# A change to a kernel

A Trainium2 kernel in Tile for eight cores. Each change is traced through the code before it is run; then its result is given, and at the end why.

## The inputs

From the reference program:

~~~python
kernel_name = 'mk_seq_postln_d1_jaxref_r4_fa5f1f'
~~~

The reference program's inputs, by name, type and shape, before any split over the cores:

~~~text
L0_attn_x: bfloat16 [8, 1024, 256]
L0_attn_Wq: bfloat16 [256, 256]
L0_attn_bq: bfloat16 [256]
L0_attn_Wdown: bfloat16 [256, 64]
L0_attn_bdown: bfloat16 [64]
L0_attn_Wup: bfloat16 [64, 512]
L0_attn_bup: bfloat16 [512]
L0_attn_Wout: bfloat16 [256, 256]
L0_attn_bout: bfloat16 [256]
L0_ffn_w_router: bfloat16 [256]
L0_ffn_W1: bfloat16 [256, 1024]
L0_ffn_b1: bfloat16 [1024]
L0_ffn_W2: bfloat16 [1024, 256]
L0_ffn_b2: bfloat16 [256]
~~~

## The kernel

This version passes the check below.

~~~python
import numpy as np
import concourse.bass as bass
import concourse.tile as tile
from concourse import mybir
from concourse.replica_groups import get_cc_xor_peer_info
F32 = mybir.dt.float32
BF16 = mybir.dt.bfloat16
ALU = mybir.AluOpType
ACTF = mybir.ActivationFunctionType
AX = mybir.AxisListType
ENG = mybir.EngineType
NB = 8
D = 256
H = 16
F = 1024
GROUPS = ((0, 1, 2), (3, 4, 5), (6, 7))
def input_shard_spec():
    return {"L0_attn_x": (None, ("core_a", "core_b", "hbm"), None)}
def kernel(tc, ins, outs):
    nc = tc.nc
    x = ins["L0_attn_x"]
    out = outs[0]
    from contextlib import ExitStack
    with ExitStack() as es:
        es.enter_context(tc.manual_schedule(engines={ENG.PE, ENG.Activation, ENG.DVE, ENG.Pool, ENG.SP}))
        const = es.enter_context(tc.tile_pool(name="const", bufs=1))
        work = es.enter_context(tc.tile_pool(name="work", bufs=2))
        keep = es.enter_context(tc.tile_pool(name="keep", bufs=1))
        small = es.enter_context(tc.tile_pool(name="small", bufs=4))
        ps = es.enter_context(tc.tile_pool(name="ps", bufs=1, space=bass.MemoryType.PSUM))
        x_sb = keep.tile([128, NB, D], BF16, name="x_sb")
        x1 = keep.tile([128, NB, D], BF16, name="x1")
        x1t = keep.tile([128, 2, NB * 128], BF16, name="x1t")
        score = keep.tile([128, NB], F32, name="score")
        sig = keep.tile([128, NB], F32, name="sig")
        wsel = keep.tile([128, NB], F32, name="wsel")
        srow = keep.tile([1, NB, 128], F32, name="srow")
        sgat = [keep.tile([1, 8, 128], F32, name=f"sgat{b}") for b in range(NB)]
        zout = keep.tile([128, NB, D], BF16, name="zout")
        land = [keep.tile([128, 8, D], BF16, name=f"land{b}") for b in range(NB)]
        wdown = const.tile([128, 2, 64], BF16, name="wdown")
        wup = const.tile([64, 512], BF16, name="wup")
        wq = const.tile([128, 2, D], BF16, name="wq")
        wout = const.tile([128, 2, D], BF16, name="wout")
        rows = const.tile([1, 6, 512], BF16, name="rows")
        bdown = const.tile([64, 1], BF16, name="bdown")
        wr_b = const.tile([128, D], BF16, name="wr_b")
        wr_c = const.tile([128, 2], BF16, name="wr_c")
        w1 = const.tile([128, 2, F], BF16, name="w1")
        w2 = const.tile([128, 8, D], BF16, name="w2")
        b1c = const.tile([128, 8], BF16, name="b1c")
        nc.sync.dma_start(out=wdown[:], in_=ins["L0_attn_Wdown"][:, :].rearrange("(k p) c -> p k c", p=128))
        nc.scalar.dma_start(out=wup[:], in_=ins["L0_attn_Wup"][:, :])
        nc.sync.dma_start(out=x_sb[:, 0:1, :], in_=x[0:1, :, :].rearrange("b t d -> t b d"))
        nc.scalar.dma_start(out=wq[:], in_=ins["L0_attn_Wq"][:, :].rearrange("(k p) c -> p k c", p=128))
        nc.sync.dma_start(out=bdown[:], in_=ins["L0_attn_bdown"][:].unsqueeze(1))
        nc.sync.dma_start(out=rows[0:1, 1, :], in_=ins["L0_attn_bup"][:].unsqueeze(0))
        nc.scalar.dma_start(out=rows[0:1, 0, 0:D], in_=ins["L0_attn_bq"][:].unsqueeze(0))
        nc.sync.dma_start(out=x_sb[:, 1:8, :], in_=x[1:8, :, :].rearrange("b t d -> t b d"))
        nc.sync.dma_start(out=wout[:], in_=ins["L0_attn_Wout"][:, :].rearrange("(k p) c -> p k c", p=128))
        nc.sync.dma_start(out=wr_b[:], in_=ins["L0_ffn_w_router"][:].unsqueeze(0).to_broadcast([128, D]))
        nc.sync.dma_start(out=rows[0:1, 2, 0:D], in_=ins["L0_attn_bout"][:].unsqueeze(0))
        nc.sync.dma_start(out=wr_c[:], in_=ins["L0_ffn_w_router"][:].rearrange("(k p) -> p k", p=128),
                          allow_slow_non_contiguous=True)
        nc.sync.dma_start(out=w1[:], in_=ins["L0_ffn_W1"][:, :].rearrange("(k p) c -> p k c", p=128))
        nc.sync.dma_start(out=b1c[:], in_=ins["L0_ffn_b1"][:].rearrange("(k p) -> p k", p=128),
                          allow_slow_non_contiguous=True)
        nc.sync.dma_start(out=w2[:], in_=ins["L0_ffn_W2"][:, :].rearrange("(k p) c -> p k c", p=128))
        nc.sync.dma_start(out=rows[0:1, 3, 0:D], in_=ins["L0_ffn_b2"][:].unsqueeze(0))
        ident = const.tile([128, 128], BF16, name="ident")
        nc.gpsimd.memset(ident[:], 0.0)
        nc.gpsimd.affine_select(out=ident[:], in_=ident[:], pattern=[[-1, 128]], compare_op=ALU.not_equal,
                                fill=1.0, base=0, channel_multiplier=1)
        e0 = const.tile([128, 128], BF16, name="e0")
        nc.gpsimd.memset(e0[:], 0.0)
        nc.gpsimd.memset(e0[0:1, :], 1.0)
        bias_all = const.tile([128, 4, 192], BF16, name="bias_all")
        nc.gpsimd.memset(bias_all[:], 0.0)
        identf = const.tile([128, 128], F32, name="identf")
        mhalf = const.tile([128, 1], F32, name="mhalf")
        nc.gpsimd.memset(mhalf[:], -0.5)
        jst = const.tile([128, 32], BF16, name="jst")
        tall = const.tile([128, 1920], BF16, name="tall")
        tie = const.tile([128, 1024], BF16, name="tie")
        sw = const.tile([128, 1], F32, name="sw")
        wall = const.tile([128, 2, 4, 192], BF16, name="wall")
        wdt = const.tile([64, 2, 128], BF16, name="wdt")
        wox = const.tile([128, 2, 258], BF16, name="wox")
        wlo = const.tile([128, 2, 2], BF16, name="wlo")
        acc = const.tile([128, 2, 2], F32, name="acc")
        junk = const.tile([128, D], F32, name="junk")
        xw = const.tile([128, 2, 258], BF16, name="xw")
        boutx = const.tile([128, 258], BF16, name="boutx")
        boutlo = const.tile([128, 2], BF16, name="boutlo")
        bacc = const.tile([1, 2], F32, name="bacc")
        b2x = const.tile([128, D], BF16, name="b2x")
        b1f = const.tile([128, 8], F32, name="b1f")
        with nc.allow_low_precision("0/1 sums"):
            nc.vector.tensor_reduce(out=jst[:], in_=ident[:].rearrange("p (i m) -> p m i", i=4), axis=AX.X, op=ALU.add)
        tbank = ps.tile([128, 4, 2, 128], BF16, name="tbank", tag="t")
        turn = [0]
        def tps():
            turn[0] += 1
            return tbank[:, turn[0] % 4]
        T = [dict() for _ in range(NB)]
        warm = const.tile([128, 512], BF16, name="warm")
        nc.vector.memset(warm[:], 0.0)
        warm_ps = ps.tile([128, 512], F32, name="warm_ps", tag="h", bufs=2)
        for _ in range(7):
            nc.tensor.matmul(warm_ps[:], warm[:, 0:128], warm[:], start=True, stop=True)
        def a1(b):
            t = T[b]
            xt_ps = tps()
            for k in range(2):
                nc.tensor.transpose(xt_ps[:, k, :], x_sb[:, b, 128 * k:128 * k + 128], ident[:])
            t["xt"] = xt = work.tile([128, 2, 128], BF16, name="xt", bufs=4)
            nc.scalar.copy(out=xt[:], in_=xt_ps)
        wdt_ps = tps()
        for k in range(2):
            nc.tensor.transpose(wdt_ps[0:64, k, :], wdown[:, k, :], ident[:])
        nc.vector.tensor_copy(out=wdt[:], in_=wdt_ps[0:64, :, :])
        a1(0)
        bps = ps.tile([128, 512], F32, name="bps", tag="y")
        for k in range(2):
            cps = ps.tile([128, 512], F32, name="cps", tag="h", bufs=2)
            nc.tensor.matmul(cps[:], wdt[:, k, :], wup[:], start=True, stop=True)
            src = cps[:].rearrange("p (g two d) -> p g two d", two=2, d=16)
            nc.vector.tensor_copy(
                out=wall[:, k, :, 64:128].rearrange("p q (g d) -> p q g d", d=4),
                in_=src[:, :, 0, :].rearrange("p g (q d) -> p q g d", d=4))
            nc.scalar.copy(
                out=wall[:, k, :, 128:192].rearrange("p q (g d) -> p q g d", d=16),
                in_=src[:, :, 1, :].rearrange("p (q g) d -> p q g d", g=4))
            nc.vector.tensor_copy(
                out=wall[:, k, :, 0:64].rearrange("p q (h d) -> p q h d", d=4),
                in_=wq[:, k, :].rearrange("p (h q d) -> p q h d", q=4, d=4))
        nc.tensor.matmul(bps[0:1, :], bdown[:], wup[:], start=True, stop=False)
        nc.tensor.matmul(bps[0:1, :], e0[0:1, 0:1], rows[0:1, 1, :], start=False, stop=True)
        bsrc = bps[0:1, :].rearrange("p (g two d) -> p g two d", two=2, d=16)
        nc.vector.tensor_copy(out=bias_all[0:1, :, 0:64].rearrange("p q (h d) -> p q h d", d=4),
                              in_=rows[0:1, 0, 0:D].rearrange("p (h q d) -> p q h d", q=4, d=4))
        nc.vector.tensor_copy(out=bias_all[0:1, :, 64:128].rearrange("p q (g d) -> p q g d", d=4),
                              in_=bsrc[:, :, 0, :].rearrange("p g (q d) -> p q g d", d=4))
        nc.scalar.copy(out=bias_all[0:1, :, 128:192].rearrange("p q (g d) -> p q g d", d=16),
                       in_=bsrc[:, :, 1, :].rearrange("p (q g) d -> p q g d", g=4))
        def late_constants():
            nc.gpsimd.tensor_copy(out=identf[:], in_=ident[:])
            nc.gpsimd.memset(xw[:], 0.0)
            for k in range(2):
                nc.gpsimd.tensor_copy(out=xw[:, k, 128 * k:128 * k + 128], in_=ident[:])
                nc.gpsimd.tensor_copy(out=xw[:, k, 256:257], in_=wr_c[:, k:k + 1])
                nc.gpsimd.memset(xw[:, k, 257:258], 1.0)
            nc.gpsimd.memset(boutx[:], 0.0)
            nc.gpsimd.memset(boutlo[:], 0.0)
            for k in range(2):
                nc.gpsimd.tensor_copy(out=wox[:, k, 0:256], in_=wout[:, k, :])
                nc.vector.scalar_tensor_tensor(out=junk[:], in0=wout[:, k, :], scalar=1.0, in1=wr_b[:],
                                               op0=ALU.mult, op1=ALU.mult, accum_out=acc[:, k, 0:1])
                nc.vector.tensor_reduce(out=acc[:, k, 1:2], in_=wout[:, k, :], axis=AX.X, op=ALU.add)
            nc.vector.tensor_copy(out=wox[:, :, 256:258], in_=acc[:])
            nc.vector.tensor_tensor(out=wlo[:], in0=acc[:], in1=wox[:, :, 256:258], op=ALU.subtract)
            nc.vector.tensor_reduce(out=sw[:], in_=wr_b[:], axis=AX.X, op=ALU.add)
            nc.gpsimd.tensor_copy(out=boutx[0:1, 0:256], in_=rows[0:1, 2, 0:D])
            nc.vector.scalar_tensor_tensor(out=junk[0:1, :], in0=rows[0:1, 2, 0:D], scalar=1.0, in1=wr_b[0:1, :],
                                           op0=ALU.mult, op1=ALU.mult, accum_out=bacc[:, 0:1])
            nc.vector.tensor_reduce(out=bacc[:, 1:2], in_=rows[0:1, 2, 0:D], axis=AX.X, op=ALU.add)
            nc.vector.tensor_copy(out=boutx[0:1, 256:258], in_=bacc[:])
            nc.vector.tensor_tensor(out=boutlo[0:1, :], in0=bacc[:], in1=boutx[0:1, 256:258], op=ALU.subtract)
            nc.gpsimd.memset(b2x[:], 0.0)
            nc.gpsimd.tensor_copy(out=b2x[0:1, :], in_=rows[0:1, 3, 0:D])
            nc.gpsimd.tensor_copy(out=b1f[:], in_=b1c[:])
        def tie_constant(step):
            if step == 0:
                nc.gpsimd.memset(tall[:], 0.0)
            elif step == 1:
                nc.gpsimd.affine_select(out=tall[:], in_=tall[:], pattern=[[1, 1920]], compare_op=ALU.is_ge,
                                        fill=-1e-30, base=-896, channel_multiplier=-1)
            else:
                pid = nc.gpsimd.partition_id()
                nc.gpsimd.tensor_copy(out=tie[:], in_=tall[:, bass.ds(896 - pid * 128, 1024)])
        cc = es.enter_context(tc.collective(
            replica_groups=[list(range(8))],
            shared_outs=[t[:] for t in sgat] + [t[:] for t in land], sems=16))
        GP = 14
        def a2(b):
            t = T[b]
            xt = t["xt"]
            qkv = ps.tile([128, 4, 256], F32, name="qkv", tag="qkv")
            for k in range(2):
                for i in range(4):
                    for q in range(4):
                        nc.tensor.matmul(qkv[32 * q:32 * q + 32, i, 0:192], xt[:, k, 32 * i:32 * i + 32],
                                         wall[:, k, q, :], start=(k == 0 and i % 2 == 0), stop=False, skip_group_check=True)
            for half in range(2):
                for q in range(4):
                    nc.tensor.matmul(qkv[32 * q:32 * q + 32, 2 * half:2 * half + 2, 0:192], e0[:, 0:32],
                                     bias_all[:, q, :].unsqueeze(1).to_broadcast([128, 2, 192]),
                                     start=False, stop=True, skip_group_check=True)
            t["qkvs"] = qkvs = work.tile([128, 3, 4, 64], BF16, name="qkvs", bufs=3)
            nc.scalar.copy(out=qkvs[:].rearrange("p s i c -> p i s c"),
                           in_=qkv[:, :, 0:192].rearrange("p i (s c) -> p i s c", s=3))
        def a3(b):
            t = T[b]
            qkvs = t["qkvs"]
            t["v2"] = v2 = work.tile([128, 256, 2], BF16, name="v2", bufs=4)
            nc.gpsimd.tensor_copy(out=v2[:], in_=qkvs[:, 2].rearrange("p i c -> p (i c)").unsqueeze(2)
                                  .to_broadcast([128, 256, 2]))
        def b1_(b):
            t = T[b]
            qkvs = t["qkvs"]
            t["pqk"] = pqk = work.tile([128, 4, 16, 16, 4], BF16, name="pqk")
            q_ = qkvs[:, 0].rearrange("p i (h d) -> p (i h) d", d=4)
            k_ = qkvs[:, 1].rearrange("p i (g d) -> p i g d", d=4)
            for eng, g0, g1 in ((nc.gpsimd, GP, 16), (nc.vector, 0, GP)):
                n = g1 - g0
                if n == 0:
                    continue
                eng.tensor_tensor(
                    out=pqk[:, :, :, g0:g1, :],
                    in0=q_.rearrange("p (i h) d -> p i h d", i=4).unsqueeze(3).to_broadcast([128, 4, 16, n, 4]),
                    in1=k_[:, :, g0:g1, :].unsqueeze(2).to_broadcast([128, 4, 16, n, 4]), op=ALU.mult)
        def b2_(b):
            t = T[b]
            pqk = t["pqk"]
            t["s"] = s_ps = ps.tile([128, 2, 256], F32, name="s_ps", tag="s")
            pq = pqk[:].rearrange("p i h g d -> p i (h g) d")
            for j in range(4):
                for i in range(4):
                    nc.tensor.matmul(s_ps[32 * i:32 * i + 32, 0, :], jst[:], pq[:, i, :, j],
                                     start=(j == 0), stop=(j == 3), skip_group_check=True)
            for j in range(4):
                for q in range(4):
                    nc.tensor.matmul(s_ps[32 * q:32 * q + 32, 1, :].rearrange("p (i g h) -> p i h g", g=4, i=4), jst[:],
                                     pqk[:, :, :, 4 * q:4 * q + 4, j],
                                     start=(j == 0), stop=False, skip_group_check=True)
        def c1(b):
            t = T[b]
            t["nmax"] = nmax = small.tile([128, 16], BF16, name="nmax")
            nc.vector.tensor_reduce(out=nmax[:], in_=t["s"][:, 0, :].rearrange("p (h g) -> p h g", g=16),
                                    axis=AX.X, op=ALU.max, negate=True)
        def c2(b):
            t = T[b]
            s_ps = t["s"]
            for i in range(4):
                for q in range(4):
                    nc.tensor.matmul(
                        s_ps[32 * q:32 * q + 32, 1, 64 * i:64 * i + 64].rearrange("p (g h) -> p g h", g=4),
                        ident[:, 32 * i:32 * i + 32], t["nmax"][:].unsqueeze(1).to_broadcast([128, 4, 16]),
                        start=False, stop=True, skip_group_check=True)
            t["e"] = e = work.tile([128, 4, 4, 16], BF16, name="e", bufs=3)
            nc.scalar.activation(out=e[:].rearrange("p i g h -> p (i g h)"), in_=s_ps[:, 1, :], func=ACTF.Exp, scale=0.25)
        def d1(b):
            t = T[b]
            t["pa"] = pa = work.tile([128, 16, 16, 16], BF16, name="pa")
            ev = t["e"][:].rearrange("p i g h -> p (i g) h")
            vv = t["v2"][:]
            for eng, a0, a1_ in ((nc.gpsimd, GP, 16), (nc.vector, 0, GP)):
                n = a1_ - a0
                if n == 0:
                    continue
                eng.tensor_tensor(
                    out=pa[:, a0:a1_].rearrange("p a d h -> p (a d) h").rearrange("p a (h u) -> p a h u", u=2),
                    in0=ev[:, a0:a1_].unsqueeze(2).to_broadcast([128, n, 16, 16]),
                    in1=vv[:, 16 * a0:16 * a1_, :].unsqueeze(2).to_broadcast([128, 16 * n, 8, 2]), op=ALU.mult)
        def d2(b):
            t = T[b]
            t["o"] = o_ps = ps.tile([128, 272], F32, name="o_ps", tag="o")
            for j in range(4):
                for i in range(4):
                    nc.tensor.matmul(o_ps[32 * i:32 * i + 32, 256:272], jst[:], t["e"][:, i, j, :],
                                     start=(j == 0), stop=(j == 3), skip_group_check=True)
            for j in range(4):
                for i in range(4):
                    nc.tensor.matmul(o_ps[32 * i:32 * i + 32, 0:256], jst[:],
                                     t["pa"][:, 4 * i + j].rearrange("p d h -> p (d h)"),
                                     start=(j == 0), stop=(j == 3), skip_group_check=True)
        def e1(b):
            t = T[b]
            o_ps = t["o"]
            rs = small.tile([128, 16], F32, name="rs")
            nc.vector.reciprocal(out=rs[:], in_=o_ps[:, 256:272])
            t["on"] = on = work.tile([128, 256], BF16, name="on")
            nc.vector.tensor_tensor(out=on[:].rearrange("p (h d) -> p d h", d=16),
                                    in0=o_ps[:, 0:256].rearrange("p (d h) -> p d h", h=16),
                                    in1=rs[:].unsqueeze(1).to_broadcast([128, 16, 16]), op=ALU.mult)
        def e2(b):
            t = T[b]
            ot_ps = tps()
            for k in range(2):
                nc.tensor.transpose(ot_ps[:, k, :], t["on"][:, 128 * k:128 * k + 128], ident[:])
            t["ot"] = ot = work.tile([128, 2, 128], BF16, name="ot")
            nc.scalar.copy(out=ot[:], in_=ot_ps)
        def e3(b):
            t = T[b]
            ot = t["ot"]
            t["y"] = y = ps.tile([128, 512], F32, name="y", tag="y")
            nc.tensor.matmul(y[:, 0:258], e0[:], boutx[:], start=True, stop=False, skip_group_check=True)
            nc.tensor.matmul(y[:, 256:258], e0[:], boutlo[:], start=False, stop=False, skip_group_check=True)
            for k in range(2):
                nc.tensor.matmul(y[:, 0:258], t["xt"][:, k, :], xw[:, k, :], start=False, stop=False,
                                 skip_group_check=True)
            for k in range(2):
                nc.tensor.matmul(y[:, 0:258], ot[:, k, :], wox[:, k, :], start=False, stop=False,
                                 skip_group_check=True)
                nc.tensor.matmul(y[:, 256:258], ot[:, k, :], wlo[:, k, :], start=False, stop=(k == 1),
                                 skip_group_check=True)
        def f1(b):
            t = T[b]
            y = t["y"]
            t["nm"] = nm = small.tile([128, 1], F32, name="nm")
            nc.vector.tensor_scalar(out=nm[:], in0=y[:, 257:258], scalar1=-1.0 / D, scalar2=None, op0=ALU.mult)
            t["t1"] = t1 = small.tile([128, 1], F32, name="t1")
            nc.vector.scalar_tensor_tensor(out=t1[:], in0=nm[:], scalar=sw[:], in1=y[:, 256:257],
                                           op0=ALU.mult, op1=ALU.add)
            sq = work.tile([128, D], BF16, name="sq")
            t["var"] = var = small.tile([128, 1], F32, name="var")
            nc.scalar.activation(out=sq[:], in_=y[:, 0:D], func=ACTF.Square, bias=nm[:], accum_out=var[:])
        def f2(b):
            t = T[b]
            y = t["y"]
            rstd = small.tile([128, 1], F32, name="rstd")
            nc.gpsimd.tensor_scalar(out=rstd[:], in0=t["var"][:], scalar1=1.0 / D, scalar2=1e-5, op0=ALU.mult, op1=ALU.add)
            nc.gpsimd.tensor_tensor(out=rstd[:], in0=rstd[:], in1=mhalf[:], op=ALU.pow)
            nmr = small.tile([128, 1], F32, name="nmr")
            nc.gpsimd.tensor_tensor(out=nmr[:], in0=t["nm"][:], in1=rstd[:], op=ALU.mult)
            nc.gpsimd.tensor_tensor(out=score[:, b:b + 1], in0=t["t1"][:], in1=rstd[:], op=ALU.mult)
            nc.scalar.activation(out=x1[:, b, :], in_=y[:, 0:D], func=ACTF.Identity, bias=nmr[:], scale=rstd[:])
        def f3(b):
            sr_ps = T[b]["y"][0:1, 384:512]
            nc.tensor.matmul(sr_ps, score[:, b:b + 1], identf[:], start=True, stop=True, skip_group_check=True)
            nc.scalar.copy(out=srow[:, b, :], in_=sr_ps)
            cc.remote_dma_broadcast_einops(sgat[b][:], srow[:, b, :], remote_sem=cc.sems[b], repeat="R p f -> S p R f")
        def g1(b):
            xt1_ps = tps()
            for k in range(2):
                nc.tensor.transpose(xt1_ps[:, k, :], x1[:, b, 128 * k:128 * k + 128], ident[:])
            nc.scalar.copy(out=x1t[:, :, 128 * b:128 * b + 128], in_=xt1_ps)
            th = small.tile([128, 1], F32, name="th")
            nc.scalar.activation(out=th[:], in_=score[:, b:b + 1], func=ACTF.Tanh, scale=0.5)
            nc.gpsimd.tensor_scalar(out=sig[:, b:b + 1], in0=th[:], scalar1=0.25, scalar2=0.25, op0=ALU.mult, op1=ALU.add)
        def r0(b):
            t = T[b]
            cc.wait_inc(cc.sems[b], 16, acquire=[sgat[b][:]])
            t["sall"] = sall = work.tile([128, 1024], F32, name="sall")
            nc.sync.dma_start(out=sall[:], in_=sgat[b][:].rearrange("p r f -> p (r f)").unsqueeze(1).to_broadcast([1, 128, 1024]))
        def r1(b):
            t = T[b]
            cmpj = work.tile([128, 1024], BF16, name="cmpj")
            rank = small.tile([128, 1], F32, name="rank")
            nc.vector.scalar_tensor_tensor(out=cmpj[:], in0=t["sall"][:], scalar=score[:, b:b + 1], in1=tie[:],
                                           op0=ALU.subtract, op1=ALU.is_gt, accum_out=rank[:])
            nc.vector.scalar_tensor_tensor(out=wsel[:, b:b + 1], in0=rank[:], scalar=511.5, in1=sig[:, b:b + 1],
                                           op0=ALU.is_lt, op1=ALU.mult)
        HT = {}
        def w1_(group, fbs):
            n = 128 * len(group)
            c0 = 128 * group[0]
            if group not in HT:
                HT[group] = work.tile([128, 8, 512], BF16, name="ht", bufs=3)
            ht = HT[group]
            for fb in fbs:
                h_ps = ps.tile([128, 512], F32, name="h_ps", tag="h", bufs=2)
                for k in range(2):
                    nc.tensor.matmul(h_ps[:, 0:n], w1[:, k, 128 * fb:128 * fb + 128], x1t[:, k, c0:c0 + n],
                                     start=(k == 0), stop=(k == 1))
                nc.scalar.activation(out=ht[:, fb, 0:n], in_=h_ps[:, 0:n], func=ACTF.Gelu_apprx_tanh,
                                     bias=b1f[:, fb:fb + 1])
        def w2_(group, gi):
            b = group[gi]
            ht = HT[group]
            p = ps.tile([128, 512], F32, name="p", tag="h", bufs=2)
            nc.tensor.matmul(p[:, 0:D], e0[:], b2x[:], start=True, stop=False)
            for fb in range(8):
                nc.tensor.matmul(p[:, 0:D], ht[:, fb, 128 * gi:128 * gi + 128], w2[:, fb, :],
                                 start=False, stop=(fb == 7))
            T[b]["p"] = p
        def z1(b):
            t = T[b]
            t["z"] = z = work.tile([128, D], F32, name="z")
            zs = small.tile([128, 1], F32, name="zs")
            nc.vector.scalar_tensor_tensor(out=z[:], in0=t["p"][:, 0:D], scalar=wsel[:, b:b + 1], in1=x1[:, b, :],
                                           op0=ALU.mult, op1=ALU.add, accum_out=zs[:])
            t["nm2"] = nm = small.tile([128, 1], F32, name="nm2")
            nc.vector.tensor_scalar(out=nm[:], in0=zs[:], scalar1=-1.0 / D, scalar2=None, op0=ALU.mult)
            sq2 = work.tile([128, D], BF16, name="sq2")
            t["var2"] = var2 = small.tile([128, 1], F32, name="var2")
            nc.scalar.activation(out=sq2[:], in_=z[:], func=ACTF.Square, bias=nm[:], accum_out=var2[:])
        def z2(b):
            t = T[b]
            rstd2 = small.tile([128, 1], F32, name="rstd2")
            nc.gpsimd.tensor_scalar(out=rstd2[:], in0=t["var2"][:], scalar1=1.0 / D, scalar2=0.25e-5, op0=ALU.mult, op1=ALU.add)
            nc.gpsimd.tensor_tensor(out=rstd2[:], in0=rstd2[:], in1=mhalf[:], op=ALU.pow)
            nc.vector.tensor_scalar(out=zout[:, b, :], in0=t["z"][:], scalar1=t["nm2"][:], scalar2=rstd2[:],
                                    op0=ALU.add, op1=ALU.mult)
        def send(tiles):
            for arm in tc.SwitchCoreId([ENG.Pool, ENG.SP], n=128):
                rank = arm.logical % 8
                if rank == 0:
                    for b in tiles:
                        nc.sync.dma_start(out=out[b, 0:128, :], in_=zout[:, b, :])
                else:
                    info = get_cc_xor_peer_info(arm.logical, rank)
                    for b in tiles:
                        cc.remote_dma(land[b][:, rank, :], zout[:, b, :], remote_sem=cc.sems[8 + b],
                                      pid=info.peer_pid, routing_id=info.peer_routing_id,
                                      dma_engine_mask=info.peer_dma_mask)
        def recv(tiles):
            for arm in tc.SwitchCoreId([ENG.Pool, ENG.SP], n=128):
                rank = arm.logical % 8
                if rank == 0:
                    total = 0
                    for r in range(1, 8):
                        total += bin(get_cc_xor_peer_info(arm.logical + r, r).peer_dma_mask).count("1")
                    for b in tiles:
                        cc.wait_inc(cc.sems[8 + b], total, acquire=[land[b][:]])
                        nc.sync.dma_start(out=out[b, 128:1024, :].rearrange("(r p) d -> p r d", p=128),
                                          in_=land[b][:, 1:8, :])
        def ok(b):
            return 0 <= b < NB
        G0, G1, G2 = GROUPS
        a2(0)
        for t in range(NB):
            if t == 6:
                w1_(G0, (0, 1))
            if t == 7:
                w2_(G0, 0)
            if ok(t - 2):
                e3(t - 2)
            if ok(t + 1):
                a1(t + 1)
            b1_(t)
            if t == 0:
                a3(0)
                late_constants()
            if t in (1, 2, 3):
                tie_constant(t - 1)
            if ok(t - 2):
                f1(t - 2)
            if ok(t + 1):
                a2(t + 1)
            if t == 6:
                w1_(G0, (2, 3))
            b2_(t)
            if t == 6:
                w1_(G0, (4, 5, 6, 7))
            if t == 7:
                z1(0)
                w2_(G0, 1)
            if ok(t - 1):
                d1(t - 1)
                d2(t - 1)
            if ok(t - 2):
                f2(t - 2)
            if ok(t + 1):
                a3(t + 1)
            c1(t)
            c2(t)
            if t == 7:
                z2(0)
                z1(1)
                w2_(G0, 2)
            if ok(t - 4):
                r1(t - 4)
            if ok(t - 2):
                f3(t - 2)
                g1(t - 2)
            if ok(t - 1):
                e1(t - 1)
                e2(t - 1)
            if ok(t - 3):
                r0(t - 3)
        e3(6)
        w1_(G1, (0, 1))
        f1(6)
        d1(7)
        z2(1)
        z1(2)
        w1_(G1, (2, 3, 4))
        d2(7)
        f2(6)
        z2(2)
        send((0, 1, 2))
        f3(6)
        g1(6)
        e1(7)
        e2(7)
        r1(4)
        r0(5)
        w1_(G1, (5, 6, 7))
        e3(7)
        f1(7)
        w2_(G1, 0)
        r1(5)
        f2(7)
        z1(3)
        f3(7)
        g1(7)
        w2_(G1, 1)
        z2(3)
        z1(4)
        r0(6)
        w1_(G2, (0, 1, 2, 3))
        w2_(G1, 2)
        z2(4)
        z1(5)
        w1_(G2, (4, 5, 6, 7))
        r1(6)
        z2(5)
        send((3, 4, 5))
        r0(7)
        w2_(G2, 0)
        r1(7)
        z1(6)
        w2_(G2, 1)
        z2(6)
        z1(7)
        send((6,))
        recv((0, 1, 2, 3, 4, 5))
        z2(7)
        send((7,))
        recv((6, 7))
~~~

## The check

Each version is built for the chip and then run in the instruction-level simulator with its race detector on. The run must end, and the outputs must be finite and agree with the reference within bounds. A version can fail by a data race, a semaphore race, a deadlock, NaN or inf, wrong values, a read of memory that it has not written, or a refusal by the build. The simulator fills memory that was never written with NaN and refuses most reads of bytes that still belong to an earlier tile. Tile gives a tile its slot at its first write; tiles of one tag take their slots in the order in which the code first writes them, while other ready work may be reordered; a deadlock over slots is found when the kernel is built.

## Change 1, to the kernel above

~~~diff
--- before.py
+++ after.py
@@ -13,7 +13,7 @@
 D = 256
 H = 16
 F = 1024
-GROUPS = ((0, 1, 2), (3, 4, 5), (6, 7))
+GROUPS = ((0, 1, 2, 3), (4, 5, 6, 7))
 def input_shard_spec():
     return {"L0_attn_x": (None, ("core_a", "core_b", "hbm"), None)}
 def kernel(tc, ins, outs):
@@ -35,7 +35,8 @@
         sig = keep.tile([128, NB], F32, name="sig")
         wsel = keep.tile([128, NB], F32, name="wsel")
         srow = keep.tile([1, NB, 128], F32, name="srow")
-        sgat = [keep.tile([1, 8, 128], F32, name=f"sgat{b}") for b in range(NB)]
+        sgall = keep.tile([NB, 8, 128], F32, name="sgall")
+        sgat = [sgall[b:b + 1] for b in range(NB)]
         zout = keep.tile([128, NB, D], BF16, name="zout")
         land = [keep.tile([128, 8, D], BF16, name=f"land{b}") for b in range(NB)]
         wdown = const.tile([128, 2, 64], BF16, name="wdown")
@@ -55,7 +56,11 @@
         nc.scalar.dma_start(out=wq[:], in_=ins["L0_attn_Wq"][:, :].rearrange("(k p) c -> p k c", p=128))
         nc.sync.dma_start(out=bdown[:], in_=ins["L0_attn_bdown"][:].unsqueeze(1))
         nc.sync.dma_start(out=rows[0:1, 1, :], in_=ins["L0_attn_bup"][:].unsqueeze(0))
-        nc.scalar.dma_start(out=rows[0:1, 0, 0:D], in_=ins["L0_attn_bq"][:].unsqueeze(0))
+        nc.sync.dma_start(out=rows[0:1, 0, 0:D], in_=ins["L0_attn_bq"][:].unsqueeze(0))
+        warm = const.tile([128, 512], BF16, name="warm")
+        nc.vector.memset(warm[:], 0.0)
+        wact = const.tile([128, 1], F32, name="wact")
+        nc.scalar.activation(out=wact[:], in_=warm[:, 0:1], func=ACTF.Exp)
         nc.sync.dma_start(out=x_sb[:, 1:8, :], in_=x[1:8, :, :].rearrange("b t d -> t b d"))
         nc.sync.dma_start(out=wout[:], in_=ins["L0_attn_Wout"][:, :].rearrange("(k p) c -> p k c", p=128))
         nc.sync.dma_start(out=wr_b[:], in_=ins["L0_ffn_w_router"][:].unsqueeze(0).to_broadcast([128, D]))
@@ -103,10 +108,8 @@
             turn[0] += 1
             return tbank[:, turn[0] % 4]
         T = [dict() for _ in range(NB)]
-        warm = const.tile([128, 512], BF16, name="warm")
-        nc.vector.memset(warm[:], 0.0)
         warm_ps = ps.tile([128, 512], F32, name="warm_ps", tag="h", bufs=2)
-        for _ in range(7):
+        for _ in range(5):
             nc.tensor.matmul(warm_ps[:], warm[:, 0:128], warm[:], start=True, stop=True)
         def a1(b):
             t = T[b]
@@ -120,6 +123,12 @@
             nc.tensor.transpose(wdt_ps[0:64, k, :], wdown[:, k, :], ident[:])
         nc.vector.tensor_copy(out=wdt[:], in_=wdt_ps[0:64, :, :])
         a1(0)
+        for k in range(2):
+            nc.vector.tensor_copy(
+                out=wall[:, k, :, 0:64].rearrange("p q (h d) -> p q h d", d=4),
+                in_=wq[:, k, :].rearrange("p (h q d) -> p q h d", q=4, d=4))
+        nc.vector.tensor_copy(out=bias_all[0:1, :, 0:64].rearrange("p q (h d) -> p q h d", d=4),
+                              in_=rows[0:1, 0, 0:D].rearrange("p (h q d) -> p q h d", q=4, d=4))
         bps = ps.tile([128, 512], F32, name="bps", tag="y")
         for k in range(2):
             cps = ps.tile([128, 512], F32, name="cps", tag="h", bufs=2)
@@ -131,44 +140,43 @@
             nc.scalar.copy(
                 out=wall[:, k, :, 128:192].rearrange("p q (g d) -> p q g d", d=16),
                 in_=src[:, :, 1, :].rearrange("p (q g) d -> p q g d", g=4))
-            nc.vector.tensor_copy(
-                out=wall[:, k, :, 0:64].rearrange("p q (h d) -> p q h d", d=4),
-                in_=wq[:, k, :].rearrange("p (h q d) -> p q h d", q=4, d=4))
         nc.tensor.matmul(bps[0:1, :], bdown[:], wup[:], start=True, stop=False)
         nc.tensor.matmul(bps[0:1, :], e0[0:1, 0:1], rows[0:1, 1, :], start=False, stop=True)
         bsrc = bps[0:1, :].rearrange("p (g two d) -> p g two d", two=2, d=16)
-        nc.vector.tensor_copy(out=bias_all[0:1, :, 0:64].rearrange("p q (h d) -> p q h d", d=4),
-                              in_=rows[0:1, 0, 0:D].rearrange("p (h q d) -> p q h d", q=4, d=4))
         nc.vector.tensor_copy(out=bias_all[0:1, :, 64:128].rearrange("p q (g d) -> p q g d", d=4),
                               in_=bsrc[:, :, 0, :].rearrange("p g (q d) -> p q g d", d=4))
         nc.scalar.copy(out=bias_all[0:1, :, 128:192].rearrange("p q (g d) -> p q g d", d=16),
                        in_=bsrc[:, :, 1, :].rearrange("p (q g) d -> p q g d", g=4))
-        def late_constants():
-            nc.gpsimd.tensor_copy(out=identf[:], in_=ident[:])
-            nc.gpsimd.memset(xw[:], 0.0)
+        def late_pool(step):
+            if step == 0:
+                nc.gpsimd.memset(xw[:], 0.0)
+                for k in range(2):
+                    nc.gpsimd.tensor_copy(out=xw[:, k, 128 * k:128 * k + 128], in_=ident[:])
+                    nc.gpsimd.tensor_copy(out=xw[:, k, 256:257], in_=wr_c[:, k:k + 1])
+                    nc.gpsimd.memset(xw[:, k, 257:258], 1.0)
+            else:
+                nc.gpsimd.memset(boutx[:], 0.0)
+                nc.gpsimd.memset(boutlo[:], 0.0)
+                for k in range(2):
+                    nc.gpsimd.tensor_copy(out=wox[:, k, 0:256], in_=wout[:, k, :])
+                nc.gpsimd.tensor_copy(out=boutx[0:1, 0:256], in_=rows[0:1, 2, 0:D])
+                nc.gpsimd.tensor_copy(out=identf[:], in_=ident[:])
+                nc.gpsimd.memset(b2x[:], 0.0)
+                nc.gpsimd.tensor_copy(out=b2x[0:1, :], in_=rows[0:1, 3, 0:D])
+                nc.gpsimd.tensor_copy(out=b1f[:], in_=b1c[:])
+        def late_dve():
             for k in range(2):
-                nc.gpsimd.tensor_copy(out=xw[:, k, 128 * k:128 * k + 128], in_=ident[:])
-                nc.gpsimd.tensor_copy(out=xw[:, k, 256:257], in_=wr_c[:, k:k + 1])
-                nc.gpsimd.memset(xw[:, k, 257:258], 1.0)
-            nc.gpsimd.memset(boutx[:], 0.0)
-            nc.gpsimd.memset(boutlo[:], 0.0)
-            for k in range(2):
-                nc.gpsimd.tensor_copy(out=wox[:, k, 0:256], in_=wout[:, k, :])
                 nc.vector.scalar_tensor_tensor(out=junk[:], in0=wout[:, k, :], scalar=1.0, in1=wr_b[:],
                                                op0=ALU.mult, op1=ALU.mult, accum_out=acc[:, k, 0:1])
                 nc.vector.tensor_reduce(out=acc[:, k, 1:2], in_=wout[:, k, :], axis=AX.X, op=ALU.add)
-            nc.vector.tensor_copy(out=wox[:, :, 256:258], in_=acc[:])
-            nc.vector.tensor_tensor(out=wlo[:], in0=acc[:], in1=wox[:, :, 256:258], op=ALU.subtract)
-            nc.vector.tensor_reduce(out=sw[:], in_=wr_b[:], axis=AX.X, op=ALU.add)
-            nc.gpsimd.tensor_copy(out=boutx[0:1, 0:256], in_=rows[0:1, 2, 0:D])
             nc.vector.scalar_tensor_tensor(out=junk[0:1, :], in0=rows[0:1, 2, 0:D], scalar=1.0, in1=wr_b[0:1, :],
                                            op0=ALU.mult, op1=ALU.mult, accum_out=bacc[:, 0:1])
+            nc.vector.tensor_copy(out=wox[:, :, 256:258], in_=acc[:])
             nc.vector.tensor_reduce(out=bacc[:, 1:2], in_=rows[0:1, 2, 0:D], axis=AX.X, op=ALU.add)
+            nc.vector.tensor_tensor(out=wlo[:], in0=acc[:], in1=wox[:, :, 256:258], op=ALU.subtract)
             nc.vector.tensor_copy(out=boutx[0:1, 256:258], in_=bacc[:])
+            nc.vector.tensor_reduce(out=sw[:], in_=wr_b[:], axis=AX.X, op=ALU.add)
             nc.vector.tensor_tensor(out=boutlo[0:1, :], in0=bacc[:], in1=boutx[0:1, 256:258], op=ALU.subtract)
-            nc.gpsimd.memset(b2x[:], 0.0)
-            nc.gpsimd.tensor_copy(out=b2x[0:1, :], in_=rows[0:1, 3, 0:D])
-            nc.gpsimd.tensor_copy(out=b1f[:], in_=b1c[:])
         def tie_constant(step):
             if step == 0:
                 nc.gpsimd.memset(tall[:], 0.0)
@@ -180,45 +188,55 @@
                 nc.gpsimd.tensor_copy(out=tie[:], in_=tall[:, bass.ds(896 - pid * 128, 1024)])
         cc = es.enter_context(tc.collective(
             replica_groups=[list(range(8))],
-            shared_outs=[t[:] for t in sgat] + [t[:] for t in land], sems=16))
+            shared_outs=[sgall[:]] + [t[:] for t in land], sems=16))
         GP = 14
-        def a2(b):
+        def a2(b, split=False):
             t = T[b]
             xt = t["xt"]
             qkv = ps.tile([128, 4, 256], F32, name="qkv", tag="qkv")
-            for k in range(2):
-                for i in range(4):
-                    for q in range(4):
-                        nc.tensor.matmul(qkv[32 * q:32 * q + 32, i, 0:192], xt[:, k, 32 * i:32 * i + 32],
-                                         wall[:, k, q, :], start=(k == 0 and i % 2 == 0), stop=False, skip_group_check=True)
+            t["qkvs"] = qkvs = work.tile([128, 3, 4, 64], BF16, name="qkvs", bufs=3)
+            def evict(i0, i1, s0, s1):
+                nc.scalar.copy(out=qkvs[:, s0:s1, i0:i1, :].rearrange("p s i c -> p i s c"),
+                               in_=qkv[:, i0:i1, 64 * s0:64 * s1].rearrange("p i (s c) -> p i s c", s=s1 - s0))
             for half in range(2):
+                for k in range(2):
+                    for i in (2 * half, 2 * half + 1):
+                        for q in range(4):
+                            nc.tensor.matmul(qkv[32 * q:32 * q + 32, i, 0:192], xt[:, k, 32 * i:32 * i + 32],
+                                             wall[:, k, q, :], start=(k == 0 and i % 2 == 0), stop=False,
+                                             skip_group_check=True)
                 for q in range(4):
                     nc.tensor.matmul(qkv[32 * q:32 * q + 32, 2 * half:2 * half + 2, 0:192], e0[:, 0:32],
                                      bias_all[:, q, :].unsqueeze(1).to_broadcast([128, 2, 192]),
                                      start=False, stop=True, skip_group_check=True)
-            t["qkvs"] = qkvs = work.tile([128, 3, 4, 64], BF16, name="qkvs", bufs=3)
-            nc.scalar.copy(out=qkvs[:].rearrange("p s i c -> p i s c"),
-                           in_=qkv[:, :, 0:192].rearrange("p i (s c) -> p i s c", s=3))
+                if split:
+                    evict(2 * half, 2 * half + 2, 0, 2)
+            if split:
+                evict(0, 4, 2, 3)
+            else:
+                evict(0, 4, 0, 3)
         def a3(b):
             t = T[b]
             qkvs = t["qkvs"]
             t["v2"] = v2 = work.tile([128, 256, 2], BF16, name="v2", bufs=4)
             nc.gpsimd.tensor_copy(out=v2[:], in_=qkvs[:, 2].rearrange("p i c -> p (i c)").unsqueeze(2)
                                   .to_broadcast([128, 256, 2]))
-        def b1_(b):
+        def b1_(b, split=False):
             t = T[b]
             qkvs = t["qkvs"]
             t["pqk"] = pqk = work.tile([128, 4, 16, 16, 4], BF16, name="pqk")
-            q_ = qkvs[:, 0].rearrange("p i (h d) -> p (i h) d", d=4)
+            q_ = qkvs[:, 0].rearrange("p i (h d) -> p i h d", d=4)
             k_ = qkvs[:, 1].rearrange("p i (g d) -> p i g d", d=4)
-            for eng, g0, g1 in ((nc.gpsimd, GP, 16), (nc.vector, 0, GP)):
-                n = g1 - g0
-                if n == 0:
-                    continue
+            if split:
+                parts = ((nc.vector, 0, 2, 0, 16), (nc.vector, 2, 4, 0, 16))
+            else:
+                parts = ((nc.gpsimd, 0, 4, GP, 16), (nc.vector, 0, 4, 0, GP))
+            for eng, i0, i1, g0, g1 in parts:
+                n, m = g1 - g0, i1 - i0
                 eng.tensor_tensor(
-                    out=pqk[:, :, :, g0:g1, :],
-                    in0=q_.rearrange("p (i h) d -> p i h d", i=4).unsqueeze(3).to_broadcast([128, 4, 16, n, 4]),
-                    in1=k_[:, :, g0:g1, :].unsqueeze(2).to_broadcast([128, 4, 16, n, 4]), op=ALU.mult)
+                    out=pqk[:, i0:i1, :, g0:g1, :],
+                    in0=q_[:, i0:i1].unsqueeze(3).to_broadcast([128, m, 16, n, 4]),
+                    in1=k_[:, i0:i1, g0:g1, :].unsqueeze(2).to_broadcast([128, m, 16, n, 4]), op=ALU.mult)
         def b2_(b):
             t = T[b]
             pqk = t["pqk"]
@@ -329,7 +347,7 @@
             sr_ps = T[b]["y"][0:1, 384:512]
             nc.tensor.matmul(sr_ps, score[:, b:b + 1], identf[:], start=True, stop=True, skip_group_check=True)
             nc.scalar.copy(out=srow[:, b, :], in_=sr_ps)
-            cc.remote_dma_broadcast_einops(sgat[b][:], srow[:, b, :], remote_sem=cc.sems[b], repeat="R p f -> S p R f")
+            cc.remote_dma_broadcast_einops(sgat[b], srow[:, b, :], remote_sem=cc.sems[b], repeat="R p f -> S p R f")
         def g1(b):
             xt1_ps = tps()
             for k in range(2):
@@ -340,9 +358,9 @@
             nc.gpsimd.tensor_scalar(out=sig[:, b:b + 1], in0=th[:], scalar1=0.25, scalar2=0.25, op0=ALU.mult, op1=ALU.add)
         def r0(b):
             t = T[b]
-            cc.wait_inc(cc.sems[b], 16, acquire=[sgat[b][:]])
-            t["sall"] = sall = work.tile([128, 1024], F32, name="sall")
-            nc.sync.dma_start(out=sall[:], in_=sgat[b][:].rearrange("p r f -> p (r f)").unsqueeze(1).to_broadcast([1, 128, 1024]))
+            cc.wait_inc(cc.sems[b], 16, acquire=[sgat[b]])
+            t["sall"] = sall = work.tile([128, 1024], F32, name="sall", bufs=6)
+            nc.sync.dma_start(out=sall[:], in_=sgat[b].rearrange("p r f -> p (r f)").unsqueeze(1).to_broadcast([1, 128, 1024]))
         def r1(b):
             t = T[b]
             cmpj = work.tile([128, 1024], BF16, name="cmpj")
@@ -356,7 +374,7 @@
             n = 128 * len(group)
             c0 = 128 * group[0]
             if group not in HT:
-                HT[group] = work.tile([128, 8, 512], BF16, name="ht", bufs=3)
+                HT[group] = work.tile([128, 8, 512], BF16, name="ht", bufs=2)
             ht = HT[group]
             for fb in fbs:
                 h_ps = ps.tile([128, 512], F32, name="h_ps", tag="h", bufs=2)
@@ -417,105 +435,120 @@
                                           in_=land[b][:, 1:8, :])
         def ok(b):
             return 0 <= b < NB
-        G0, G1, G2 = GROUPS
-        a2(0)
+        G0, G1 = GROUPS
+        a2(0, split=True)
+        a1(1)
         for t in range(NB):
-            if t == 6:
-                w1_(G0, (0, 1))
-            if t == 7:
-                w2_(G0, 0)
+            if ok(t - 2):
+                d2(t - 2)
+            if ok(t - 1):
+                c2(t - 1)
+            b1_(t, split=(t == 0))
+            if t == 0:
+                a3(0)
+                late_pool(0)
+            if ok(t - 2):
+                e1(t - 2)
+            if ok(t - 3):
+                f2(t - 3)
+            if ok(t + 1):
+                a2(t + 1)
+            b2_(t)
+            if ok(t - 2):
+                e2(t - 2)
+            if ok(t + 2):
+                a1(t + 2)
+            if ok(t - 1):
+                d1(t - 1)
+            if ok(t + 1):
+                a3(t + 1)
+            if t == 0:
+                late_pool(1)
+            if t in (1, 2, 3):
+                tie_constant(t - 1)
+            if ok(t - 3):
+                f3(t - 3)
+                g1(t - 3)
+            if t == 1:
+                late_dve()
             if ok(t - 2):
                 e3(t - 2)
-            if ok(t + 1):
-                a1(t + 1)
-            b1_(t)
-            if t == 0:
-                a3(0)
-                late_constants()
-            if t in (1, 2, 3):
-                tie_constant(t - 1)
+            c1(t)
             if ok(t - 2):
                 f1(t - 2)
-            if ok(t + 1):
-                a2(t + 1)
-            if t == 6:
-                w1_(G0, (2, 3))
-            b2_(t)
-            if t == 6:
-                w1_(G0, (4, 5, 6, 7))
-            if t == 7:
-                z1(0)
-                w2_(G0, 1)
-            if ok(t - 1):
-                d1(t - 1)
-                d2(t - 1)
-            if ok(t - 2):
-                f2(t - 2)
-            if ok(t + 1):
-                a3(t + 1)
-            c1(t)
-            c2(t)
-            if t == 7:
-                z2(0)
-                z1(1)
-                w2_(G0, 2)
-            if ok(t - 4):
-                r1(t - 4)
-            if ok(t - 2):
-                f3(t - 2)
-                g1(t - 2)
-            if ok(t - 1):
-                e1(t - 1)
-                e2(t - 1)
-            if ok(t - 3):
-                r0(t - 3)
+            if ok(t - 5):
+                r0(t - 5)
+        d2(6)
+        c2(7)
+        e1(6)
+        f2(5)
+        w1_(G0, (0,))
+        d1(7)
+        e2(6)
+        w1_(G0, (1,))
+        f3(5)
+        g1(5)
         e3(6)
-        w1_(G1, (0, 1))
         f1(6)
-        d1(7)
-        z2(1)
-        z1(2)
-        w1_(G1, (2, 3, 4))
+        w1_(G0, (2, 3))
         d2(7)
+        r0(3)
         f2(6)
-        z2(2)
-        send((0, 1, 2))
+        e1(7)
+        e2(7)
+        w1_(G0, (4,))
         f3(6)
         g1(6)
-        e1(7)
-        e2(7)
-        r1(4)
-        r0(5)
-        w1_(G1, (5, 6, 7))
         e3(7)
         f1(7)
-        w2_(G1, 0)
-        r1(5)
+        w1_(G0, (5, 6, 7))
         f2(7)
-        z1(3)
+        r1(0)
+        r0(4)
         f3(7)
         g1(7)
+        w2_(G0, 0)
+        z1(0)
+        r1(1)
+        r1(2)
+        r0(5)
+        z2(0)
+        w2_(G0, 1)
+        z1(1)
+        r1(3)
+        z2(1)
+        w1_(G1, (0, 1))
+        w2_(G0, 2)
+        z1(2)
+        z2(2)
+        w1_(G1, (2, 3))
+        w2_(G0, 3)
+        z1(3)
+        r0(6)
+        z2(3)
+        send((0, 1))
+        w1_(G1, (4, 5))
+        r1(4)
+        r0(7)
+        send((2, 3))
+        w1_(G1, (6, 7))
+        r1(5)
+        recv((0, 1, 2, 3))
+        w2_(G1, 0)
+        r1(6)
+        z1(4)
         w2_(G1, 1)
-        z2(3)
-        z1(4)
-        r0(6)
-        w1_(G2, (0, 1, 2, 3))
-        w2_(G1, 2)
+        r1(7)
         z2(4)
         z1(5)
-        w1_(G2, (4, 5, 6, 7))
-        r1(6)
+        w2_(G1, 2)
         z2(5)
-        send((3, 4, 5))
-        r0(7)
-        w2_(G2, 0)
-        r1(7)
         z1(6)
-        w2_(G2, 1)
+        send((4, 5))
+        w2_(G1, 3)
         z2(6)
         z1(7)
         send((6,))
-        recv((0, 1, 2, 3, 4, 5))
         z2(7)
         send((7,))
-        recv((6, 7))
+        recv((4, 5, 6, 7))
~~~

### Trace

1. Inventory, in diff order.
 - `GROUPS` becomes two groups of four; `w1_` then runs with n = 512.
 - Eight `sgat` tiles become partitions 0–7 of one `sgall` [8, 8, 128] F32.
 - The `bq` load moves to the SP queue; `warm` and its memset move up; `wact` and an early Exp are added; warm-up matmuls drop from 7 to 5.
 - The q columns of `wall` and `bias_all` are written earlier.
 - `late_constants` splits into `late_pool(0/1)` and `late_dve`.
 - `shared_outs` holds `sgall[:]`.
 - `a2` goes half by half, with optional split evictions; `b1_` gets a split over i.
 - `sall` gets bufs=6, `ht` bufs=2.
 - The main loop and tail are reordered; `a1` now runs two blocks ahead, `c2`, `d2`, `e1`, `e2` come one trip later, and `f2`, `f3`, `g1` trail `e3` by one trip.

2. Space. `sgat` took 8 × 4096 B per partition and `sgall` takes 4096 B, so 28 KiB is freed. `sall` grows by 4 × 4096 B = 16 KiB, and `ht` shrinks by 8192 B. The net is 20 KiB less. PSUM: t 1, h 2, y 1, qkv 2 (4·256·4 = 4096 B), s 1, o 1, which is 8 banks, unchanged.

3. Does `a2` by halves break accumulation? i = 0,1 fill bytes 0–2047 (first bank) and i = 2,3 fill the second. `start=(k == 0 and i % 2 == 0)` fires once per bank and quadrant, at i = 0 and i = 2. i = 1 finds clear bits and overwrites; k = 1 and the bias matmuls add. The first eviction reads `qkv[:, 0:2, 0:128]` in one bank while the PE moves to the other. The three split evictions cover s 0–1 for both halves and then s = 2, so all of `qkvs` is written before `a3(0)`. That is sound.

4. `b1_` split: two DVE parts over i 0–2 and 2–4, g 0–16, cover all of `pqk`. The unsplit form covers g 14–16 on Pool and 0–14 on DVE. Shapes [128, m, 16, n, 4] agree on both inputs.

5. Constants. `warm` is memset on DVE before the ACT Exp reads `warm[:, 0:1]`. Outside `late_dve` itself, the first reader of `xw`, `wox`, `wlo`, `boutx`, `boutlo` is `e3(0)` at t = 2; `late_pool` runs at t = 0 and `late_dve` at t = 1. `late_dve` reads `acc` and `bacc` only after their writes, and the `boutx` memset precedes both partial writes. `identf` is first read in `f3(0)` at t = 3, and `tie` in `r1(0)` in the tail. Each name has an earlier writer.

6. Rotating tiles of the attention part.
 - s (1 slot): `b2_(t)` writes, `c1(t)` reads, `c2(t)` ends it on trip t+1 ahead of `b2_(t+1)`.
 - o (1 slot): `d2(t-2)`, then `e1(t-2)` on the same trip.
 - pa (2): `d1(t-1)` on trip t, `d2(t-1)` on trip t+1.
 - v2 (4): written on trip b−1, read on trip b+1.
 - y (1): `e3(b)` on trip b+2, but `f2(b)` and `f3(b)` on trip b+3, before `e3(b+1)`.
 None of these needs a slot ahead of its release in text order.

7. xt (`bufs=4`, untouched by the diff). The writer is `nc.scalar.copy(out=xt[:], in_=xt_ps)` in `a1`. The last reader is in `e3`: `nc.tensor.matmul(y[:, 0:258], t["xt"][:, k, :], xw[:, k, :], ...)`. Block order: `a1(0)` and `a1(1)` before the loop, `a1(2)` at t = 0, `a1(3)` at t = 1. The four slots are then full, and `e3(0)` has not been written yet. At t = 2, `a1(4)` stands above `e3(0)`. Can it still proceed?

8. Trip t = 2. The ACT copy of `a1(4)` waits for the PE matmuls of `e3(0)`. On the PE ahead of `e3(0)` are `d2(0)`, `c2(1)`, `a2(3)`, `b2_(2)`, `e2(0)` and the transposes of `a1(4)`. Their ACT inputs are queued before the `a1(4)` copy, including the `ot(0)` copy. `e3(0)` takes the y slot from `bps`, whose readers are long past. No `f3` exists yet. So the PE reaches `e3(0)`, and the copy is released; the wait goes forward in text order but closes no cycle.

9. Trip t = 3. `a1(5)`: its ACT copy needs the slot of xt(1), whose last reader is `e3(1)`, later on the same trip. `e3(1)` writes a new y in the single y slot, so y(0) must be released. The last reader of y(0) is `nc.scalar.copy(out=srow[:, b, :], in_=sr_ps)` in `f3(0)`, with `sr_ps = T[b]["y"][0:1, 384:512]`. In text order on trip 3 the calls are `e2(1)`, `a1(5)`, `d1(2)`, `a3(4)`, `tie_constant(2)`, `f3(0)`, `g1(0)`, `e3(1)`. The `srow` copy is on ACT behind the `a1(5)` copy.

10. The cycle: ACT copy `a1(5)` → PE `e3(1)` (xt slot) → ACT `srow` copy of `f3(0)` (y slot) → ACT copy `a1(5)` (queue position). The Trainium skill's PSUM page states that ScalarE's queue is strict FIFO, so the third edge cannot be skipped at run time. Could the scheduler swap the two ACT copies? `manual_schedule(engines={ENG.PE, ENG.Activation, ...})` names ACT and PE, so their written order stands.

11. A second edge on the same trip: `g1(0)`'s transposes go to `tbank`, one bank, which the `a1(5)` copy reads. If same-bank pairs of two engines are ordered, `g1(0)` waits for that copy and `e3(1)` stands behind `g1(0)` on the PE. This closes the same loop without y.

12. Does the version before have this? There `a1(t+1)` takes the slot of xt(t−3), read by `e3(t-3)` on trip t−1. It was already past, so the old distance had a trip to spare. The new distance is `a1(t+2)` against `e3(t-2)`: five live blocks in four slots.

13. Remaining places. `sall` with 6 slots: at most blocks 0–3 are live before `r1(0)`, and later `r0` calls keep below six. h tag: each `p` is read by its `z1` before two more h tiles are needed. `recv((0, 1, 2, 3))` stands after both sends of blocks 0–3 and all `f3` broadcasts, so no peer waits on rank 0 there. `acquire=[sgat[b]]` names one partition inside `sgall[:]`; the tracker's code is not printed, and nothing shown contradicts it.

14. Weighing. The cycle at t = 3 depends only on slot counts and written order, so it holds on every schedule that keeps the ACT order. It comes in the main loop, before any tail change matters, and slot deadlocks are found during the build. The forecast is a deadlock over the xt and y slots. The doubt left is whether the manual order might yield to slot pressure.

Verdict before the run: it deadlocks (chance of passing: 5 in 100).

### Result

The version deadlocked.

~~~text
concourse.bass_interp.DeadlockException: Deadlock detected!
Tile xt_811 (needed by I-812, InstTensorCopy from kernel.py::120) is waiting for a slot of tag 'xt' (without tag= or offset=, a tile's tag is its name) of pool 'work' (bufs=4); all of that tag's slots are held by xt_269, xt_361, xt_475, xt_636.
If the tiles on a line above must be live at the same time, raise bufs= for their tag or give some of them another tag.
Core 0, ins I-822, InstTensorCopy from kernel.py::349 deadlocked waiting for instruction I-812, InstTensorCopy from kernel.py::120 to start in instruction I-822
Core 0, ins I-823, InstRemoteDMABroadcastHostgenTriggerAnt from kernel.py::350 deadlocked waiting for instruction I-822, InstTensorCopy from kernel.py::349 to complete in instruction I-823
Core 0, ins I-824, InstMatmult from kernel.py::354 deadlocked waiting for instruction I-812, InstTensorCopy from kernel.py::120 to complete in instruction I-824
Core 0, ins I-825, InstMatmult from kernel.py::354 deadlocked waiting for instruction I-812, InstTensorCopy from kernel.py::120 to complete in instruction I-825
Core 0, ins I-825, InstMatmult from kernel.py::354 deadlocked waiting for instruction I-824, InstMatmult from kernel.py::354 to start in instruction I-825
Core 0, ins I-826, InstTensorCopy from kernel.py::355 deadlocked waiting for instruction I-824, InstMatmult from kernel.py::354 to complete in instruction I-826
Core 0, ins I-826, InstTensorCopy from kernel.py::355 deadlocked waiting for instruction I-825, InstMatmult from kernel.py::354 to complete in instruction I-826
Core 0, ins I-826, InstTensorCopy from kernel.py::355 deadlocked waiting for instruction I-812, InstTensorCopy from kernel.py::120 to start in instruction I-826
Core 0, ins I-826, InstTensorCopy from kernel.py::355 deadlocked waiting for instruction I-822, InstTensorCopy from kernel.py::349 to start in instruction I-826
Core 0, ins I-828, InstActivation from kernel.py::357 deadlocked waiting for in
~~~

## Trying a fix

Steps 9 and 10 found this. xt_811, needed by I-812 at line 120, is block 5's tile; the four holders are blocks 1 to 4. I-822 at line 349 is the `srow` copy of `f3(0)`, waiting for I-812 to start. `bufs=5` supplies the fifth live block.

~~~diff
--- before.py
+++ after.py
@@ -117,5 +117,5 @@
             for k in range(2):
                 nc.tensor.transpose(xt_ps[:, k, :], x_sb[:, b, 128 * k:128 * k + 128], ident[:])
-            t["xt"] = xt = work.tile([128, 2, 128], BF16, name="xt", bufs=4)
+            t["xt"] = xt = work.tile([128, 2, 128], BF16, name="xt", bufs=5)
             nc.scalar.copy(out=xt[:], in_=xt_ps)
         wdt_ps = tps()
~~~

With five slots, `a1(t + 2)` takes the slot that `e3(t - 3)` freed on the previous trip, so no wait points forward. The cost is 512 B per partition against 20 KiB freed. The other tags hold their releases before their next writes in text order, tail included. The doubt left is a fault hidden so far: the partition slices of `sgall`, or a race around the reordered sends and receives. Chance of passing: 88 in 100.

The patched version passed the check.

The run confirms that a fifth `xt` slot removes the deadlock and that the doubts about `sgall` and the reordered sends and receives come to nothing in this check; the patched version was not run on a chip. The patch cures the fault: it adds no order and keeps the whole change. It gives up 512 B per partition. No other tag has shown a shortage.

## Why change 1 failed

The rule is that a tile's first write waits while all slots of its tag are held, and that rule is in the message. It becomes a deadlock when the read that would free a slot has to wait, under the written order that `manual_schedule` keeps, for work that is queued after the blocked write. Before the change `a1(t + 1)` came after `e3(t - 2)` and reused a slot whose reader had been issued one trip earlier.

On a chip. The build stops while the instructions are being ordered, so no program exists and nothing reaches a chip.

The trace in hindsight. The forecast was right, and steps 7 to 10 decided it. Step 11 was conditional, "If same-bank pairs of two engines are ordered"; I-824 and I-825 waiting for I-812 to complete settles it, so two routes close the cycle.

The doubt in step 14, whether manual order yields to slot pressure, is settled: it did not. The second half of step 10 had rested on the name `manual_schedule` alone. In step 13 `acquire=[sgat[b]]` rested on tracker code that is not printed; the patched version keeps those lines and passes.

To carry over. When a reorder puts a tile's first write further ahead of its last reader under a manual schedule, count the live tiles at each first write against `bufs`. If they exceed it, follow everything that the last reader waits for: what stands before it on its engine, its inputs, and the slots or banks that it and that earlier work need. If, for the last reader of every tile that holds a slot of the tag, any of these leads to work queued behind the blocked write, or to the blocked write itself, the build deadlocks.
